# A change to a kernel

A Trainium2 kernel in Tile for eight cores. Each change is traced through the code before it is run; then its result is given, and at the end why.

## The inputs

From the reference program:

~~~python
kernel_name = 'mk_sandwich_d1_jaxref_r4_b7be8c'
~~~

The reference program's inputs, by name, type and shape, before any split over the cores:

~~~text
L0_attn_x: bfloat16 [2, 4096, 256]
L0_attn_W_in: bfloat16 [1024, 256]
L0_attn_W_x: bfloat16 [34, 512]
L0_attn_W_dt: bfloat16 [512, 1]
L0_attn_b_dt: bfloat16 [512]
L0_attn_A_log: bfloat16 [512, 16]
L0_attn_B_bias: bfloat16 [16]
L0_attn_C_bias: bfloat16 [16]
L0_attn_B_norm_w: bfloat16 [16]
L0_attn_C_norm_w: bfloat16 [16]
L0_attn_rope_freqs: bfloat16 [8]
L0_attn_D: bfloat16 [512]
L0_attn_W_out: bfloat16 [256, 512]
L0_ffn_ln1_g: bfloat16 [256]
L0_ffn_ln1_b: bfloat16 [256]
L0_ffn_w1: bfloat16 [1024, 256]
L0_ffn_b1: bfloat16 [1024]
L0_ffn_ln2_g: bfloat16 [1024]
L0_ffn_ln2_b: bfloat16 [1024]
L0_ffn_w2: bfloat16 [256, 1024]
L0_ffn_b2: bfloat16 [256]
~~~

## The kernel

This version passes the check below. Parts that the changes do not touch are left out, as marked.

~~~python
import contextlib
import numpy as np
import concourse.bass as bass
from concourse import mybir
A = mybir.AluOpType
F = mybir.ActivationFunctionType
bf = mybir.dt.bfloat16
f32 = mybir.dt.float32
i32 = mybir.dt.int32
X = mybir.AxisListType.X
ENG = mybir.EngineType
NT = 9
NC = 1088
NP = 1090
SBS = [(0, 6), (6, 9)]
HALO = [48, 24, 24, 24] + [12] * 12
DECAY = 16.7
PIECES = [(64, 576), (576, 1088), (0, 64)]
def col(t):
    return 0 if t == 0 else 64 + 128 * (t - 1)
def input_shard_spec():
    return {}
def kernel(tc, ins, outs):
    nc = tc.nc
    V, S, G, T = nc.vector, nc.scalar, nc.gpsimd, nc.tensor
# ... lines 26 to 36 left out
    P = es.enter_context(tc.sbuf_pool(name="P", bufs=1))
    DR = es.enter_context(tc.tile_pool(name="DR", bufs=1, space=bass.MemoryType.DRAM))
    QF = es.enter_context(tc.sbuf_pool(name="QF", bufs=1))
    fs = contextlib.ExitStack()
    FP = fs.enter_context(tc.sbuf_pool(name="FP", bufs=1))
    F2 = fs.enter_context(tc.sbuf_pool(name="F2", bufs=3))
    PF = fs.enter_context(tc.psum_pool(name="PF", bufs=7))
    PW = fs.enter_context(tc.psum_pool(name="PW", bufs=1))
    def mm():
        return PF.tile([128, 512], f32, name="mm", tag="mm")
    def mmb():
        return PF.tile([128, 1024], bf, name="mmb", tag="mm")
    xt = P.tile([128, NT, 256], bf, name="xt")
# ... lines 50 to 54 left out
    fl = P.tile([128, 10], f32, name="fl")
    nc.sync.dma_start(out=fl[:], in_=ftab[bass.ds(pid, 1), :, :].rearrange("o p f -> (o p) f"))
    def vec(name, n, pool=P, eng=nc.sync):
        t = pool.tile([128, n], bf, name="v_" + name)
        eng.dma_start(out=t[:], in_=ins[name][:].rearrange("(c p) -> p c", p=128))
        return t
    def bc(name, o, eng=nc.sync):
        a = ins[name][:]
        eng.dma_start(out=o, in_=a.unsqueeze(0).to_broadcast([128, a.shape[0]]))
    Alog = FP.tile([128, 4, 16], bf, name="Alog")
    nc.scalar.dma_start(out=Alog[:], in_=ins["L0_attn_A_log"][:, :].rearrange("(c p) s -> p c s", p=128))
    WinT = FP.tile([128, 2, 1024], bf, name="WinT")
    nc.scalar.dma_start_transpose(WinT[:], ins["L0_attn_W_in"][:, :])
    w1T = FP.tile([128, 2, 1024], bf, name="w1T")
    w2T = FP.tile([128, 8, 256], bf, name="w2T")
    WoT = P.tile([128, 4, 256], bf, name="WoT")
# ... lines 71 to 73 left out
    wxn = FP.tile([34, 512], bf, name="wxn")
    nc.gpsimd.dma_start(out=wxn[:], in_=ins["L0_attn_W_x"][:, :])
    wdt = FP.tile([128, 4], bf, name="wdt")
# ... lines 77 to 79 left out
    g1 = vec("L0_ffn_ln1_g", 2, FP)
    be1 = vec("L0_ffn_ln1_b", 2, FP)
    be2 = vec("L0_ffn_ln2_b", 8, FP)
    b1 = vec("L0_ffn_b1", 8, FP)
    bias32 = FP.tile([128, 32], bf, name="bias32")
    nw32 = FP.tile([128, 32], bf, name="nw32")
# ... lines 86 to 89 left out
    frq = FP.tile([128, 8], bf, name="frq")
    bc("L0_attn_rope_freqs", frq[:])
    Dd = vec("L0_attn_D", 4, FP)
    b2b = FP.tile([128, 256], bf, name="b2b")
    bc("L0_ffn_b2", b2b[:])
    ident = P.tile([128, 128], bf, name="ident")
    onesb = P.tile([128, 128], bf, name="onesb")
    V.memset(onesb[:], 1.0)
    G.affine_select(out=ident[:], in_=onesb[:], pattern=[[1, 128]], compare_op=A.is_equal, fill=0.0, base=0, channel_multiplier=-1)
    mhalf = P.tile([128, 32], f32, name="mhalf")
    V.memset(mhalf[:], -0.5)
    phalf = P.tile([128, 32], f32, name="phalf")
    V.memset(phalf[:], 0.5)
    onesf = P.tile([128, 128], f32, name="onesf")
    V.memset(onesf[:], 1.0)
    o512f = FP.tile([128, 128], f32, name="o512f")
    V.memset(o512f[:], 1.0 / 512)
    tri = FP.tile([128, 128], f32, name="tri")
    G.affine_select(out=tri[:], in_=onesf[:], pattern=[[1, 128]], compare_op=A.is_ge, fill=0.0, base=0, channel_multiplier=-1)
    ntop = FP.tile([128, 128], f32, name="ntop")
    V.memset(ntop[:], 0.0)
    V.memset(ntop[0:64, :], -1.0)
    o512 = FP.tile([128, 1], bf, name="o512")
    V.memset(o512[:], 1.0 / 512)
    xz = FP.tile([128, 256], bf, name="xz")
    V.memset(xz[:], 0.0)
    o1024 = P.tile([128, 128], bf, name="o1024")
    V.memset(o1024[:], 1.0 / 1024)
    xp = P.tile([128, 4, NP], bf, name="xp")
    sz = P.tile([128, 4, NP], bf, name="sz")
    dt16 = P.tile([128, 4, NP], bf, name="dt16")
    at = ax = QF.tile([128, 4, NP], bf, name="at", tag="qa")
    rr = QF.tile([128, 4, NP], bf, name="rr", tag="qb")
    rx = QF.tile([128, 4, NP], bf, name="rx", tag="qc")
    G.memset(dt16[:, :, NC:NP], 0.0)
    G.memset(rr[:, :, NC:NP], 0.0)
    mx = FP.tile([128, NT + 1], f32, name="mx")
    V.memset(mx[:, 0:1], 0.0)
    hl = P.tile([128, 64], f32, name="hl")
    V.memset(hl[:], 0.0)
    WxT = FP.tile([128, 4, 34], bf, name="WxT")
    WxB = FP.tile([128, 4, 2, 128], bf, name="WxB")
    wdtf = FP.tile([128, 4], f32, name="wdtf")
    bdtf = FP.tile([128, 4], f32, name="bdtf")
    def rpow(o, i, n, scale, eps, half, pool):
        t = pool.tile([128, 32], f32, name="rpt")
        V.tensor_scalar(t[:, 0:n], i, scale, eps, A.mult, A.add)
        G.tensor_tensor(o, t[:, 0:n], half[:, 0:n], A.pow)
    ms_ = tc.manual_schedule(engines={ENG.Activation, ENG.PE, ENG.Pool})
# ... lines 139 to 141 left out
    warm = PW.tile([128, 512], f32, name="warm", tag="mw")
    for _ in range(22):
        T.matmul(warm[:, 0:256], o1024[:], xz[:], start=True, stop=True)
    Ac = P.tile([128, 64], f32, name="Ac")
    S.activation(Ac[:], Alog[:].rearrange("p c s -> p (c s)"), F.Exp)
    epst = FP.tile([128, 1], f32, name="epst")
    V.memset(epst[:], 1e-5)
    S.preload_act_table(F.Sqrt)
    st = FP.tile([128, NT, 6], f32, name="st")
    mv = FP.tile([128, NT, 2], f32, name="mv")
    sd = FP.tile([128, NT], f32, name="sd")
    rs = FP.tile([128, NT], f32, name="rs")
    xnT = FP.tile([128, 2, NP], bf, name="xnT")
    V.memset(mv[:, 0, :], 1.0)
    def ln_stats(g_):
        for j in g_:
            q = 64 if j == 0 else 128
            V.bn_stats(st[0:q, j, :], xt[0:q, j, :])
            if j != g_[0]:
                i = g_[g_.index(j) - 1]
                q = 64 if i == 0 else 128
                V.bn_aggr(mv[0:q, i, :], st[0:q, i, :])
        q = 64 if g_[-1] == 0 else 128
        V.bn_aggr(mv[0:q, g_[-1], :], st[0:q, g_[-1], :])
    def ln_apply(js):
        p = mmb()
        o = 0
        for j in js:
            q = 64 if j == 0 else 128
            xn = F2.tile([128, 256], bf, name="xn")
            V.tensor_scalar(xn[0:q, :], xt[0:q, j, :], mv[0:q, j, 0:1], rs[0:q, j:j + 1], A.subtract, A.mult)
            for k in range(2):
                T.transpose(p[:, k * 512 + o:k * 512 + o + q], xn[0:q, k * 128:(k + 1) * 128], ident[0:q, 0:q])
            o += q
        pv = p[:].rearrange("p (k c) -> p k c", k=2)[:, :, 0:o]
        S.activation(xnT[:, :, col(js[0]):col(js[0]) + o], pv, F.Identity)
    def proj(e0, a, b):
        n = b - a
        r = []
        if n == 64:
            p = mm()
            for e in range(4):
                for k in range(2):
                    T.matmul(p[:, e * 64:(e + 1) * 64], WinT[:, k, (e0 + e) * 128:(e0 + e + 1) * 128], xnT[:, k, a:b], start=k == 0, stop=k == 1)
            return [p]
        for e in range(4):
            p = mm()
            for k in range(2):
                T.matmul(p[:, 0:n], WinT[:, k, (e0 + e) * 128:(e0 + e + 1) * 128], xnT[:, k, a:b], start=k == 0, stop=k == 1)
            r.append(p)
        return r
    def psilu(ps_, dst, a, b, es_=range(4)):
        if b - a == 64:
            S.activation(dst[:, :, a:b], ps_[0][:, 0:256].rearrange("p (e n) -> p e n", e=4), F.Silu)
            return
        for e in es_:
            S.activation(dst[:, e, a:b], ps_[e][:, 0:b - a], F.Silu)
    def heat(n):
        for _ in range(n):
            T.matmul(warm[:, 0:256], o1024[:], xz[:], start=True, stop=True)
    absw = FP.tile([128, 4], f32, name="absw")
    def abs_sum(w, o):
        for i in range(2):
            V.tensor_reduce(absw[:, o + i:o + i + 1], w[:, i * 1024:(i + 1) * 1024], axis=X, op=A.add, apply_absolute_value=True)
    ln_stats((1, 2, 3, 4))
    S.activation(sd[:, 1:5], mv[:, 1:5, 1], F.Sqrt, bias=epst[:])
    V.bn_stats(st[:, 5, :], xt[:, 5, :])
    V.reciprocal(rs[:, 1:5], sd[:, 1:5])
    ln_apply((1, 2, 3, 4))
    pt = mmb()
    for c in range(4):
        T.transpose(pt[:, c * 34:(c + 1) * 34], wxn[:, c * 128:(c + 1) * 128], ident[0:34, 0:34])
    heat(8)
    px0 = proj(0, *PIECES[0])
    ln_stats((5, 6, 7, 8, 0))
    S.activation(sd[:, 5:9], mv[:, 5:9, 1], F.Sqrt, bias=epst[:])
    S.activation(sd[:, 0:1], mv[:, 0:1, 1], F.Sqrt, bias=epst[:])
    S.preload_act_table(F.Silu)
    V.tensor_copy(wdtf[:], wdt[:])
    V.tensor_copy(bdtf[:], bdt[:])
    V.reciprocal(rs[:, 5:9], sd[:, 5:9])
    V.reciprocal(rs[:, 0:1], sd[:, 0:1])
    V.tensor_scalar(rs[0:64, 0:1], rs[0:64, 0:1], fl[0:64, 1:2], None, A.mult)
    psilu(px0, xp, *PIECES[0], es_=(0, 1))
    ln_apply((5, 6, 7, 8))
    ln_apply((0,))
    psilu(px0, xp, *PIECES[0], es_=(2, 3))
    V.tensor_copy(WxT[:].rearrange("p c s -> p (c s)"), pt[:, 0:136])
    V.tensor_copy(WxB[:], WxT[:, :, 32:34].unsqueeze(3).to_broadcast([128, 4, 2, 128]))
    V.tensor_scalar(Ac[:], Ac[:], -1.0, -1e-4, A.mult, A.min)
    px1 = proj(0, *PIECES[1])
    psilu(px1, xp, *PIECES[1])
    abs_sum(w2T[:].rearrange("p a b -> p (a b)"), 2)
    abs_sum(w1T[:].rearrange("p a b -> p (a b)"), 0)
    W1g = P.tile([128, 2, 1024], bf, name="W1g")
    W2c = P.tile([128, 8, 257], bf, name="W2c")
    b1p = P.tile([128, 8], f32, name="b1p")
    cbc = P.tile([128, 256], f32, name="cbc")
    m1s = P.tile([128, 2], f32, name="m1s")
    t1 = FP.tile([128, 2, 1024], bf, name="t1")
    t2 = P.tile([128, 8, 256], bf, name="t2")
    w2x = FP.tile([128, 8, 256], bf, name="w2x")
    thr = FP.tile([128, 4], f32, name="thr")
    diagD = P.tile([128, 4, 128], bf, name="diagD")
    def pw():
        return PW.tile([128, 512], f32, name="mw", tag="mw")
    def flat(t):
        return t[:].rearrange("p a b -> p (a b)")
    def tern(src, tmp, tn, idx, eng=V):
        eng.tensor_scalar(tmp, src, thr[:, 2 + idx:3 + idx], None, A.is_lt)
        eng.tensor_scalar(tn, src, thr[:, idx:idx + 1], None, A.is_gt)
        eng.tensor_tensor(tn, tn, tmp, A.subtract)
    be2b = FP.tile([128, 8, 128], bf, name="be2b")
    g2f = P.tile([128, 8], f32, name="g2f")
    Ddf = P.tile([128, 4], f32, name="Ddf")
    g1f = FP.tile([128, 2], f32, name="g1f")
    G.tensor_copy(be2b[:], be2[:].unsqueeze(2).to_broadcast([128, 8, 128]))
    psilu(proj(0, *PIECES[2]), xp, *PIECES[2])
    th = FP.tile([128, NC], f32, name="th")
    lam = P.tile([128, NC], bf, name="lam")
    acc = FP.tile([128, 8], f32, name="acc")
    frqf = FP.tile([128, 8], f32, name="frqf")
    pds = []
    for a, b in PIECES:
        pl = mm()
        for c in range(4):
            T.matmul(pl[:, 0:b - a], WxB[:, c, 1, :], xp[:, c, a:b], start=c == 0, stop=c == 3)
        S.activation(th[:, a:b], pl[:, 0:b - a], F.Tanh, scale=0.5)
        pd = mm()
        for c in range(4):
            T.matmul(pd[:, 0:b - a], WxB[:, c, 0, :], xp[:, c, a:b], start=c == 0, stop=c == 3)
        pds.append(pd)
    for i, (a, b) in enumerate(PIECES):
        for c in range(4):
            S.activation(dt16[:, c, a:b], pds[i][:, 0:b - a], F.Softplus, scale=wdtf[:, c:c + 1], bias=bdtf[:, c:c + 1], **({"accum_out": acc[:, i * 4 + c:i * 4 + c + 1]} if i < 2 else {}))
    S.activation(frqf[:], frq[:], F.Softplus)
    p = pw()
    T.matmul(p[:, 0:4], onesf[:], absw[:], start=True, stop=True)
    V.tensor_copy(Ddf[:], Dd[:])
    V.tensor_copy(g1f[:], g1[:])
    V.tensor_reduce(m1s[:], p[:, 0:4].rearrange("p (a b) -> p a b", b=2), axis=X, op=A.add)
    V.tensor_scalar(m1s[:], m1s[:], 1.0 / 262144, 1e-5, A.mult, A.max)
    V.tensor_scalar(thr[:, 0:2], m1s[:], 0.5, None, A.mult)
    V.tensor_scalar(thr[:, 2:4], m1s[:], -0.5, None, A.mult)
    V.tensor_scalar(g2f[:], g2[:], m1s[:, 1:2], None, A.mult)
    V.memset(W2c[:, :, 256:257], 1.0)
    tern(flat(w2T)[:, 0:1024], flat(w2x)[:, 0:1024], flat(t2)[:, 0:1024], 1, G)
    V.tensor_scalar(lam[:], th[:], 0.5, 0.5, A.mult, A.add)
    V.tensor_tensor(lam[:, 64:65], lam[:, 64:65], fl[:, 0:1], A.max)
    RT = P.tile([128, NT, 34], bf, name="RT")
    bn = FP.tile([128, NT, 32], f32, name="bn")
    sq = FP.tile([128, NT, 32], f32, name="sq")
    ms = FP.tile([128, 2 * NT], f32, name="ms")
    r2 = FP.tile([128, 2 * NT], f32, name="r2")
    ps = mm()
    for j in range(NT):
        for c in range(4):
            T.matmul(ps[:, j * 32:j * 32 + 32], xp[:, c, col(j):col(j) + 128], WxT[:, c, 0:32], start=c == 0, stop=c == 3)
    V.tensor_tensor(bn[:], ps[:, 0:NT * 32].rearrange("p (j s) -> p j s", s=32), bias32[:].unsqueeze(1).to_broadcast([128, NT, 32]), A.add)
    V.tensor_tensor(sq[:], bn[:], bn[:], A.mult)
    V.tensor_reduce(ms[:], sq[:].rearrange("p j (b s) -> p (j b) s", b=2), axis=X, op=A.add)
    rpow(r2[:], ms[:], 2 * NT, 1.0 / 16, float(np.finfo(np.float32).eps), mhalf, F2)
    V.tensor_tensor(bn[:], bn[:], nw32[:].unsqueeze(1).to_broadcast([128, NT, 32]), A.mult)
    lb = lam[:].unsqueeze(1)
    def products(a, b, la, lz, eng):
        eng.tensor_tensor(at[:, :, a:b], dt16[:, :, a:b], lb[:, :, a:b].to_broadcast([128, 4, b - a]), A.mult)
        eng.tensor_tensor(rr[:, :, a:b], dt16[:, :, a:b], at[:, :, a:b], A.subtract)
    def products2(a, b, la, lz, eng):
        eng.tensor_tensor(rx[:, :, la:lz], rr[:, :, la + 1:lz + 1], xp[:, :, la:lz], A.mult)
        eng.tensor_tensor(ax[:, :, a:b], at[:, :, a:b], xp[:, :, a:b], A.mult)
    for i in range(2):
        tern(w1T[:, i, :], W1g[:, i, :], t1[:, i, :], 0)
    for k in range(2):
        V.tensor_scalar(W1g[:, k, :], t1[:, k, :], g1f[:, k:k + 1], None, A.mult)
    tern(flat(w2T)[:, 1024:2048], flat(w2x)[:, 1024:2048], flat(t2)[:, 1024:2048], 1)
    products(64, 576, 64, 575, V)
    accr = FP.tile([128, 1], f32, name="accr")
    V.tensor_reduce(accr[:], acc[:], axis=X, op=A.add)
    ptot = mm()
    T.matmul(ptot[:, 0:1], o512f[:], accr[:], start=True, stop=True)
    tot = P.tile([128, 1], f32, name="tot")
    V.tensor_copy(tot[:], ptot[:, 0:1])
    tots = P.tile([128, 8, 1], f32, name="tots")
    with tc.collective(replica_groups=[list(range(8))], shared_outs=[tots[:]], sems=1) as cc:
        (recv,) = cc.sems
        inc = cc.remote_dma_broadcast_einops(tots[:], tot[:], remote_sem=recv, repeat="R p f -> S p R f")
        cc.wait_inc(recv, inc, acquire=[tots[:]])
    win = FP.tile([128, 3, 4], f32, name="win")
    wa = FP.tile([128, 4, 16], f32, name="wa")
    worst = FP.tile([128, 1], f32, name="worst")
    isbad = FP.tile([128, 1], f32, name="isbad")
    badi = P.tile([1, 1], i32, name="badi")
    Av = Ac[:].rearrange("p (c s) -> p c s", s=16)
    for i, (h, s0, s1) in enumerate(((48, 0, 1), (24, 1, 4), (12, 4, 16))):
        V.tensor_reduce(win[:, i, :], dt16[:, :, 64 - h:64], axis=X, op=A.add)
        V.tensor_tensor(wa[:, :, s0:s1], Av[:, :, s0:s1], win[:, i, :].unsqueeze(2).to_broadcast([128, 4, s1 - s0]), A.mult)
    V.tensor_reduce(worst[:], wa[:].rearrange("p c s -> p (c s)"), axis=X, op=A.max)
    V.tensor_scalar(isbad[:], worst[:], -DECAY, fl[:, 1:2], A.is_gt, A.mult)
    pbad = mm()
    T.matmul(pbad[0:1, 0:1], onesf[:, 0:1], isbad[:], start=True, stop=True)
    V.tensor_copy(badi[:], pbad[0:1, 0:1])
    pm = mm()
    for j in list(range(1, NT)) + [0]:
        for c in range(4):
            T.matmul(pm[:, j:j + 1], dt16[:, c, col(j):col(j) + 128], o512[:], start=c == 0, stop=c == 3)
    md = FP.tile([128, NT], f32, name="md")
    V.tensor_scalar(frqf[:], frqf[:], float(1 / (2 * np.pi)), None, A.mult)
    V.tensor_copy(md[:], pm[:, 0:NT])
    V.tensor_tensor_scan(mx[:, 1:NT], onesf[:, 0:NT - 1], md[:, 1:NT], 0.0, A.mult, A.add)
    pc = PW.tile([128, 512], f32, name="mw", tag="mw")
    T.matmul(pc[:, 0:NT], tri[:], md[:], start=True, stop=False)
    T.matmul(pc[:, 1:NT], onesf[:], mx[:, 0:NT - 1], start=False, stop=False)
    T.matmul(pc[:, 0:1], ntop[:], md[:, 0:1], start=False, stop=True)
    pz0 = proj(4, *PIECES[0])
    psilu(pz0, sz, *PIECES[0])
    pz1 = proj(4, *PIECES[1])
    psilu(pz1, sz, *PIECES[1])
    products2(64, 576, 64, 575, V)
    products(0, 64, 0, 64, V)
    products2(0, 64, 0, 64, V)
    MG = float(1.5 * 2 ** 23)
    dg = P.tile([128, NT, 17, 128], bf, name="dg")
    md_.__exit__(None, None, None)
    def exact_state():
        FB = ff.enter_context(tc.sbuf_pool(name="FB", bufs=1))
        G_ = FB.tile([128, 64], f32, name="fG")
        cum0 = FB.tile([128, 1], f32, name="fcum")
        first = FB.tile([128, 1], f32, name="ffirst")
# ... lines 370 to 373 left out
        with tc.For_i(0, (me % 4) * 16, 1) as i:
            B1 = 65
            xb = FB.tile([128, 256], bf, name="fx")
            nc.sync.dma_start(out=xb[0:B1, :], in_=x[bass.ds(nc.s_assert_within((me - me % 4) * 1024 + i * 64, 0, 7104), B1), :])
            fst = FB.tile([128, 6], f32, name="fst")
            fmv = FB.tile([128, 2], f32, name="fmv")
            fr = FB.tile([128, 1], f32, name="fr")
            V.bn_stats(fst[0:B1, :], xb[0:B1, :])
            V.bn_aggr(fmv[0:B1, :], fst[0:B1, :])
            S.activation(fr[0:B1, :], fmv[0:B1, 1:2], F.Sqrt, bias=epst[0:B1, :])
            V.reciprocal(fr[0:B1, :], fr[0:B1, :])
            fxn = FB.tile([128, 256], bf, name="fxn")
            V.tensor_scalar(fxn[0:B1, :], xb[0:B1, :], fmv[0:B1, 0:1], fr[0:B1, :], A.subtract, A.mult)
            p = mmb()
            for k in range(2):
                T.transpose(p[:, k * 128:k * 128 + B1], fxn[0:B1, k * 128:(k + 1) * 128], ident[0:B1, 0:B1])
            fxT = FB.tile([128, 2, 128], bf, name="fxT")
            V.tensor_copy(fxT[:, :, 0:B1], p[:, 0:256].rearrange("p (k c) -> p k c", k=2)[:, :, 0:B1])
            p = mm()
            for e in range(4):
                for k in range(2):
                    T.matmul(p[:, e * 128:e * 128 + B1], WinT[:, k, e * 128:(e + 1) * 128], fxT[:, k, 0:B1], start=k == 0, stop=k == 1)
            fxp = FB.tile([128, 4, 128], bf, name="fxp")
            S.activation(fxp[:, :, 0:B1], p[:].rearrange("p (e n) -> p e n", e=4)[:, :, 0:B1], F.Silu)
            p = mm()
            for h in range(2):
                for c in range(4):
                    T.matmul(p[:, h * 128:h * 128 + B1], WxB[:, c, h, :], fxp[:, c, 0:B1], start=c == 0, stop=c == 3)
            fla = FB.tile([128, 128], f32, name="fla")
            S.activation(fla[:, 0:B1], p[:, 128:128 + B1], F.Tanh, scale=0.5)
            V.tensor_scalar(fla[:, 0:B1], fla[:, 0:B1], 0.5, 0.5, A.mult, A.add)
            V.tensor_tensor(fla[:, 0:1], fla[:, 0:1], first[:], A.max)
            V.memset(first[:], 0.0)
            fdt = FB.tile([128, 4, 128], bf, name="fdt")
            for c in range(4):
                S.activation(fdt[:, c, 0:B1], p[:, 0:B1], F.Softplus, scale=wdtf[:, c:c + 1], bias=bdtf[:, c:c + 1])
            fat = FB.tile([128, 4, 128], bf, name="fat")
            frr = FB.tile([128, 4, 128], bf, name="frr")
            V.tensor_tensor(fat[:, :, 0:B1], fdt[:, :, 0:B1], fla[:, 0:B1].unsqueeze(1).to_broadcast([128, 4, B1]), A.mult)
            V.tensor_tensor(frr[:, :, 0:B1], fdt[:, :, 0:B1], fat[:, :, 0:B1], A.subtract)
            V.tensor_tensor(fat[:, :, 0:64], fat[:, :, 0:64], fxp[:, :, 0:64], A.mult)
            frx = FB.tile([128, 4, 64], bf, name="frx")
            V.tensor_tensor(frx[:], frr[:, :, 1:65], fxp[:, :, 0:64], A.mult)
            p = mm()
            for c in range(4):
                T.matmul(p[0:64, c * 128:(c + 1) * 128], fat[:, c, 0:64], ident[:], start=True, stop=False)
                T.matmul(p[0:64, c * 128:(c + 1) * 128], frx[:, c, :], ident[:], start=False, stop=True)
            fwT = FB.tile([64, 512], bf, name="fwT")
            S.activation(fwT[:], p[0:64, :], F.Identity)
            p = mm()
            for c in range(4):
                T.matmul(p[0:64, 0:16], fxp[:, c, 0:64], WxT[:, c, 0:16], start=c == 0, stop=c == 3)
            for c in range(4):
                T.matmul(p[0:64, 16:17], fdt[:, c, 0:64], o512[:], start=c == 0, stop=c == 3)
            fmd = FB.tile([64, 1], f32, name="fmd")
            V.tensor_copy(fmd[:], p[0:64, 16:17])
            fb = FB.tile([64, 16], f32, name="fb")
            V.tensor_tensor(fb[:], p[0:64, 0:16], bias32[0:64, 0:16], A.add)
            p = mm()
            T.matmul(p[0:64, 0:1], tri[0:64, 0:64], fmd[:], start=True, stop=True)
            T.matmul(p[:, 1:2], onesf[0:64, :], fmd[:], start=True, stop=True)
            fcu = FB.tile([64, 1], f32, name="fcu")
            V.tensor_tensor(fcu[:], p[0:64, 0:1], cum0[0:64, :], A.add)
            V.tensor_tensor(cum0[:], cum0[:], p[:, 1:2], A.add)
            fsq = FB.tile([64, 16], f32, name="fsq")
            fms = FB.tile([64, 1], f32, name="fms")
# ... lines 440 to 444 left out
            fan = FB.tile([64, 2, 8], f32, name="fan")
            fkk = FB.tile([64, 2, 8], f32, name="fkk")
            fsc = FB.tile([64, 2, 8], f32, name="fsc")
            V.tensor_scalar(fan[:, 0], frqf[0:64, :], fcu[:], None, A.mult)
            V.tensor_scalar(fan[:, 1], fan[:, 0], 0.25, None, A.add)
            V.tensor_scalar(fkk[:], fan[:], MG, MG, A.add, A.subtract)
            V.tensor_tensor(fan[:], fan[:], fkk[:], A.subtract)
            S.activation(fsc[:], fan[:], F.Sin, scale=float(2 * np.pi * (1 - 2e-7)))
            fq = [FB.tile([64, 8], f32, name=f"fq{t}") for t in range(4)]
            f2 = fb[:].rearrange("p (s t) -> p s t", t=2)
# ... lines 455 to 458 left out
            fR = FB.tile([64, 16], bf, name="fR")
            fo = fR[:].rearrange("p (s t) -> p s t", t=2)
            V.tensor_tensor(fo[:, :, 0], fq[0][:], fq[1][:], A.subtract)
            V.tensor_tensor(fo[:, :, 1], fq[2][:], fq[3][:], A.add)
            fdg = FB.tile([64, 16, 64], bf, name="fdg")
            G.affine_select(out=fdg[:], in_=fR[:].unsqueeze(2).to_broadcast([64, 16, 64]), pattern=[[0, 16], [1, 64]], compare_op=A.is_equal, fill=0.0, base=0, channel_multiplier=-1)
            for c in range(4):
                fg = FB.tile([128, 16, 64], bf, name="fg")
                for h in range(2):
                    p = mm()
                    for s in range(8):
                        k = c * 16 + h * 8 + s
                        T.matmul(p[:, s * 64:(s + 1) * 64], fwT[:, c * 128:(c + 1) * 128], fdg[:, h * 8 + s, :], start=True, stop=True)
                        fE = FB.tile([128, 64], f32, name="fE")
                        S.activation(fE[:], fdt[:, c, 0:64], F.Exp, scale=Ac[:, k:k + 1])
                        V.tensor_tensor_scan(fg[:, h * 8 + s, :], fE[:], p[:, s * 64:(s + 1) * 64], G_[:, k:k + 1], A.mult, A.add)
                V.tensor_copy(G_[:, c * 16:(c + 1) * 16], fg[:, :, 63])
# ... lines 476 to 484 left out
    pmk = FP.tile([128, 8], f32, name="pmk")
    V.tensor_tensor(pmk[:], fl[:, 2:10], tots[:].rearrange("p r o -> p (r o)"), A.mult)
    off = FP.tile([128, 1], f32, name="off")
    V.tensor_reduce(off[:], pmk[:], axis=X, op=A.add)
    ang = FP.tile([128, 2, NT, 8], f32, name="ang")
    kk = FP.tile([128, 2, NT, 8], f32, name="kk")
    V.scalar_tensor_tensor(ang[:, 0], pc[:, 0:NT].unsqueeze(2).to_broadcast([128, NT, 8]), off[:], frqf[:].unsqueeze(1).to_broadcast([128, NT, 8]), A.add, A.mult)
    V.tensor_scalar(ang[:, 1], ang[:, 0], 0.25, None, A.add)
    V.tensor_scalar(kk[:], ang[:], MG, MG, A.add, A.subtract)
    V.tensor_tensor(ang[:], ang[:], kk[:], A.subtract)
    wT = P.tile([128, NT, 512], bf, name="wT")
    rT = P.tile([128, NT, 512], bf, name="rT")
    def wt(j, p):
        q = 64 if j == 0 else 128
        js = slice(col(j), col(j) + q)
        for c in range(4):
            T.matmul(p[0:q, c * 128:(c + 1) * 128], ax[:, c, js], ident[:], start=True, stop=False)
            T.matmul(p[0:q, c * 128:(c + 1) * 128], rx[:, c, js], ident[:], start=False, stop=True)
        S.activation(wT[0:q, j, :], p[0:q, :], F.Identity)
    def rt(js, p):
        for i, j in enumerate(js):
            for c in range(4):
                T.transpose(p[:, i * 512 + c * 128:i * 512 + (c + 1) * 128], rx[:, c, col(j):col(j) + 128], ident[:])
        S.activation(rT[:, js[0]:js[0] + len(js), :].rearrange("p j d -> p (j d)"), p[:, 0:len(js) * 512], F.Identity)
    for j in (1, 2, 3):
        wt(j, mm())
    sc = FP.tile([128, 2, NT, 8], f32, name="sc")
    S.activation(sc[:], ang[:], F.Sin, scale=float(2 * np.pi * (1 - 2e-7)))
    cb1 = mm()
    for m in range(8):
        for k in range(2):
            T.matmul(cb1[:, m:m + 1], t1[:, k, m * 128:(m + 1) * 128], be1[:, k:k + 1], start=k == 0, stop=k == 1)
    for m in range(8):
        T.matmul(cb1[:, 256:512], be2b[:, m, :], t2[:, m, :], start=m == 0, stop=m == 7)
    V.scalar_tensor_tensor(b1p[:], cb1[:, 0:8], m1s[:, 0:1], b1[:], A.mult, A.add)
    V.scalar_tensor_tensor(cbc[:], cb1[:, 256:512], m1s[:, 1:2], b2b[:], A.mult, A.add)
    bv = bn[:].rearrange("p j (b s) -> p (j b) s", b=2)
    V.tensor_tensor(bv, bv, r2[:].unsqueeze(2).to_broadcast([128, 2 * NT, 16]), A.mult)
    cb = FP.tile([128, NT, 16], f32, name="cb")
    V.scalar_tensor_tensor(cb[:], bn[:, :, 0:16], -1.0, bn[:, :, 16:32], A.mult, A.mult)
    m1 = FP.tile([128, NT, 2, 8], f32, name="m1")
    m2 = FP.tile([128, NT, 2, 8], f32, name="m2")
    m3 = FP.tile([128, NT, 2, 8], f32, name="m3")
    m4 = FP.tile([128, NT, 2, 8], f32, name="m4")
    bq = bn[:].rearrange("p j (b s t) -> p j b s t", b=2, t=2)
    ev, od = bq[:, :, :, :, 0], bq[:, :, :, :, 1]
    cs = sc[:, 1].unsqueeze(2).to_broadcast([128, NT, 2, 8])
    sn = sc[:, 0].unsqueeze(2).to_broadcast([128, NT, 2, 8])
    rB = RT[:, :, 0:16].rearrange("p j (s t) -> p j s t", t=2)
    rC = RT[:, :, 17:33].rearrange("p j (s t) -> p j s t", t=2)
    V.tensor_tensor(m1[:], ev, cs, A.mult)
    V.tensor_tensor(m2[:], od, sn, A.mult)
    V.tensor_tensor(m3[:], ev, sn, A.mult)
    V.tensor_tensor(m4[:], od, cs, A.mult)
    V.tensor_tensor(rB[:, :, :, 0], m1[:, :, 0], m2[:, :, 0], A.subtract)
    V.tensor_tensor(rB[:, :, :, 1], m3[:, :, 0], m4[:, :, 0], A.add)
    V.tensor_tensor(rC[:, :, :, 0], m1[:, :, 1], m2[:, :, 1], A.subtract)
    V.tensor_tensor(rC[:, :, :, 1], m3[:, :, 1], m4[:, :, 1], A.add)
    products(576, 705, 575, 704, V)
    products2(576, 705, 575, 704, V)
    def diag(j, s0, s1):
        G.affine_select(out=dg[:, j, s0:s1, :], in_=RT[:, j, s0:s1].unsqueeze(2).to_broadcast([128, s1 - s0, 128]), pattern=[[0, s1 - s0], [1, 128]], compare_op=A.is_equal, fill=0.0, base=0, channel_multiplier=-1)
    for s0 in (0, 2):
        for j in (0, 1, 2):
            V.tensor_tensor(dg[:, j, s0:s0 + 2, :], ident[:].unsqueeze(1).to_broadcast([128, 2, 128]), RT[:, j, s0:s0 + 2].unsqueeze(2).to_broadcast([128, 2, 128]), A.mult)
        for j in (3, 4, 5):
            diag(j, s0, s0 + 2)
    cbr = FP.tile([128, NT], f32, name="cbr")
    V.tensor_reduce(cbr[:], cb[:], axis=X, op=A.add)
    V.tensor_copy(RT[:, :, 16], cbr[:])
    cdr = DR.tile([16, 1024], bf, name="cdr")
    ct = FP.tile([16, 1024], bf, name="ct")
    p = mmb()
    for j in range(8):
        T.transpose(p[0:16, j * 128:(j + 1) * 128], RT[:, j + 1, 17:33], ident[:])
    V.tensor_copy(ct[:], p[0:16, :])
    nc.sync.dma_start(out=cdr[:, :], in_=ct[:])
# ... lines 562 to 564 left out
    for j in (4, 5, 0):
        wt(j, mm())
    md_.__exit__(None, None, None)
    fs.close()
    Q = es.enter_context(tc.sbuf_pool(name="Q", bufs=1, reuse_waits="tile"))
    R2 = es.enter_context(tc.sbuf_pool(name="R2", bufs=2, reuse_waits="tile"))
    R3 = es.enter_context(tc.sbuf_pool(name="R3", bufs=3, reuse_waits="tile"))
    PV = es.enter_context(tc.psum_pool(name="PV", bufs=2, reuse_waits="tile"))
    PY = es.enter_context(tc.psum_pool(name="PY", bufs=1, reuse_waits="tile"))
    PS = es.enter_context(tc.psum_pool(name="PS", bufs=2, reuse_waits="tile"))
    W0 = col(SBS[0][1])
    def banks(a, b):
        r = []
        while a < b:
            e = min(b, (a // 512 + 1) * 512)
            r.append((a, e))
            a = e
        return r
    YG = [None, None]
    class Block:
        def __init__(self, bi):
            self.bi = bi
            t0, t1 = SBS[bi]
            self.t0, self.t1 = t0, t1
            self.c0, self.c1 = col(t0), col(t1)
            self.n = self.c1 - self.c0
            self.m0 = 64 if bi == 0 else 0
            self.nm = self.n - self.m0
            self.ta = max(t0, 1)
            self.Cb = {}
            self.ys = [None] * 4
            self.gs = {}
            self.es = {}
            self.made = 0
        def load_c(self, s0):
            c = self.Cb[s0] = R2.tile([128, 4, W0 - 64], bf, name="Cb", bufs=5)
            a = self.c0 + self.m0 - 64
            nc.sync.dma_start(out=c[:, :, 0:self.nm], in_=cdr[s0:s0 + 4, a:a + self.nm].unsqueeze(0).to_broadcast([128, 4, self.nm]))
        def accumulate(self, i):
            c, s0 = i // 4, (i % 4) * 4
            nm, m0, c0 = self.nm, self.m0, self.c0
            if s0 == 0:
                y = self.ys[c] = PY.tile([128, 1024], f32, name="y")
                for a, b in banks(0, nm):
                    T.matmul(y[:, a:b], diagD[:, c, :], xp[:, c, c0 + m0 + a:c0 + m0 + b], start=True, stop=False)
                for j in range(self.ta, self.t1):
                    a = col(j) - c0 - m0
                    T.matmul(y[:, a:a + 128], rT[:, j, c * 128:(c + 1) * 128], dg[:, j, 16, :], start=False, stop=False)
            y, g = self.ys[c], self.gs.pop(i)
# ... lines 614 to 616 left out
            if s0 == 12:
                V.tensor_tensor(YG[self.bi][:, c, 0:nm], y[:, 0:nm], sz[:, c, c0 + m0:self.c1], A.mult)
        def decay(self, k):
            bi, n = self.bi, self.n
            for t in range(self.made, min(k + 1 + (0 if bi == 0 else 3), 64)):
                b0 = 64 - HALO[t % 16] if bi == 0 else 0
                if bi == 0:
                    E = R3.tile([128, W0], f32, name="E")
                else:
                    E = R3.tile([128, n], f32, name="E1", bufs=5)
                S.activation(E[:, b0:n], dt16[:, t // 16, self.c0 + b0:self.c1], F.Exp, scale=Ac[:, t:t + 1])
                self.es[t] = E
                self.made = t + 1
            return self.es.pop(k)
        def group(self, i, mid, slot):
            bi, n, m0, c0 = self.bi, self.n, self.m0, self.c0
            c, s0 = i // 4, (i % 4) * 4
            cs_ = slice(c * 128, (c + 1) * 128)
            vo = 64 if bi == 0 else 0
            if c == 0:
                self.load_c(s0)
            g = self.gs[i] = R3.tile([128, 4, W0], bf, name="g")
            for s in range(s0, s0 + 4):
                k = c * 16 + s
                b0 = 64 - HALO[s] if bi == 0 else 0
                v = PV.tile([128, 1024], f32, name="v")
                if bi == 0:
                    T.matmul(v[:, vo + b0:vo + 64], wT[0:64, 0, cs_], dg[0:64, 0, s, b0:64], start=True, stop=True)
                for j in range(self.ta, self.t1):
                    a = col(j) - c0 + vo
                    T.matmul(v[:, a:a + 128], wT[:, j, cs_], dg[:, j, s, :], start=True, stop=True)
                E = self.decay(k)
                V.tensor_tensor_scan(g[:, s - s0, b0:n], E[:, b0:n], v[:, vo + b0:vo + n], hl[:, k:k + 1], A.mult, A.add)
# ... lines 650 to 652 left out
            if bi == 0:
                V.tensor_copy(hl[:, c * 16 + s0:c * 16 + s0 + 4], g[:, :, n - 1])
            eng = V if (bi, i) == (len(SBS) - 1, 15) else G
            eng.tensor_tensor(g[:, :, m0:n], g[:, :, m0:n], self.Cb[s0][:, :, 0:self.nm], A.mult)
    def tail(bi):
        yg = YG[bi]
        t0, t1 = SBS[bi]
# ... lines 660 to 663 left out
        def small(name, *shape):
            return R2.tile([128] + list(shape), f32, name=name)
        def mm():
            return PS.tile([128, 512], f32, name="mm", tag="mm")
        xu = QF.tile([128, 2, N0, 256], f32, name="xu", tag="qb")
        x1, u = xu[:, 0], xu[:, 1]
        xm = QF.tile([128, 2, N0 * 256], bf, name="xm", tag="qc")
# ... lines 671 to 699 left out
        xns = R2.tile([128, N0, 256], bf, name="xns", bufs=1)
# ... lines 701 to 704 left out
        for j0 in range(0, nt, 4):
            j1 = min(j0 + 4, nt)
            p = PS.tile([128, 1024], bf, name="mmb", tag="mm")
# ... lines 708 to 715 left out
        a = QF.tile([128, 8, N0 * 128], bf, name="a", tag="qa")
# ... lines 717 to 727 left out
        sm = R2.tile([128, 10, N0], f32, name="sm")
        jk = R2.tile([128, 128], bf, name="jk")
# ... lines 730 to 748 left out
        N = slice(0, nt)
# ... lines 750 to 761 left out
        if bi == 0:
            every = DR.tile([8, nt, 128, 256], bf, name=f"every{bi}")
# ... lines 764 to 766 left out
        with tc.collective(replica_groups=[list(range(8))], shared_outs=[every[:] if bi == 0 else dst], sems=1) as cc:
            (recv,) = cc.sems
            cc.remote_dma_broadcast_einops(dst, mine[:, 0:nt, :], remote_sem=recv, repeat="R p j d -> S p R j d")
            for _ in range(4):
                yield
            cc.wait_inc(recv, 16, acquire=[every[:] if bi == 0 else dst])
        if bi == 0:
            nc.sync.dma_start(out=out.rearrange("(r j p) d -> r (j p d)", r=8, p=128)[:, (t0 - 1) * 32768:(t1 - 1) * 32768], in_=every[:].rearrange("r j p d -> r (j p d)"))
# ... lines 775 to 778 left out
    def l_diag():
        for c in range(4):
            S.activation(diagD[:, c, :], ident[:], F.Identity, scale=Ddf[:, c:c + 1])
    def l_w2():
        for m in range(8):
            S.activation(t2[:, m, :], t2[:, m, :], F.Identity, scale=g2f[:, m:m + 1])
    nmw = P.tile([128, 256], bf, name="nmw")
    def l_mean():
        p = PS.tile([128, 512], f32, name="mm", tag="mm")
        for m in range(8):
            T.matmul(p[:, 0:256], o1024[:], t2[:, m, :], start=m == 0, stop=m == 7)
        S.activation(nmw[:], p[:, 0:256], F.Identity, scale=-1.0)
    def l_w2c(m):
        p = PS.tile([128, 512], f32, name="mm", tag="mm")
        for i in range(2):
            T.matmul(p[:, i * 256:(i + 1) * 256], ident[:], t2[:, m + i, :], start=True, stop=False)
            T.matmul(p[:, i * 256:(i + 1) * 256], ident[:], nmw[:], start=False, stop=True)
        S.activation(W2c[:, m:m + 2, 0:256], p[:].rearrange("p (a b) -> p a b", a=2), F.Identity)
    def mmq(dt_=f32):
        return PS.tile([128, 512 if dt_ is f32 else 1024], dt_, name="mmq", tag="mm")
# ... lines 799 to 806 left out
    def late_mul(out, x0, x1):
        return lambda: G.tensor_tensor(out, x0, x1, A.mult)
# ... lines 809 to 812 left out
        prod.append(lambda hs=hs: G.tensor_tensor(rr[:, hs, e0 + 1:e1], dt16[:, hs, e0 + 1:e1], at[:, hs, e0 + 1:e1], A.subtract))
# ... lines 814 to 824 left out
    YG[0] = Q.tile([128, 4, col(SBS[0][1]) - 64], bf, name="yg0")
    YG[1] = Q.tile([128, 4, NC - col(SBS[1][0])], bf, name="yg1")
    with contextlib.nullcontext():
        side = [iter(())]
        def slot():
            next(side[0], None)
        for q in range(32):
            blk, i = blocks[q // 16], q % 16
            def mid():
                if q >= 2:
                    blocks[(q - 2) // 16].accumulate((q - 2) % 16)
                if q == 17:
                    side[0] = tail(0)
# ... lines 838 to 851 left out
~~~

## The check

Each version is built for the chip and then run in the instruction-level simulator with its race detector on. The run must end, and the outputs must be finite and agree with the reference within bounds. A version can fail by a data race, a semaphore race, a deadlock, NaN or inf, wrong values, a read of memory that it has not written, or a refusal by the build. The simulator fills memory that was never written with NaN and refuses most reads of bytes that still belong to an earlier tile. Tile gives a tile its slot at its first write; tiles of one tag take their slots in the order in which the code first writes them, while other ready work may be reordered; a deadlock over slots is found when the kernel is built. The race detector takes semaphore waits and drains, with what follows from them, as order. Queue order serves between TensorE's matmuls and transposes, except in the row-tile case below; on another engine it does not order a compute instruction's write after an earlier compute instruction's read, whatever the distance. It also counts as data races, when nothing orders them, two engines on one PSUM bank and 32-partition quadrant, reads included; two matmuls from different row tiles of one tiling mode into one bank and quadrant; and two Pool instructions in which different Q7 cores both read or both write the same 16 partitions, the cores being counted from each operand's start partition. A wait on an engine's compute instruction covers its earlier compute instructions. Most reads of SBUF or PSUM bytes last written under another tensor's name are refused, padding included.

## Change 1, to the kernel above

~~~diff
--- before.py
+++ after.py
@@ -197,8 +197,9 @@
         for e in es_:
             S.activation(dst[:, e, a:b], ps_[e][:, 0:b - a], F.Silu)
     def heat(n):
+        w = mm()
         for _ in range(n):
-            T.matmul(warm[:, 0:256], o1024[:], xz[:], start=True, stop=True)
+            T.matmul(w[:, 0:256], o1024[:], xz[:], start=True, stop=True)
     absw = FP.tile([128, 4], f32, name="absw")
     def abs_sum(w, o):
         for i in range(2):
@@ -261,8 +262,19 @@
     lam = P.tile([128, NC], bf, name="lam")
     acc = FP.tile([128, 8], f32, name="acc")
     frqf = FP.tile([128, 8], f32, name="frqf")
-    pds = []
-    for a, b in PIECES:
+    RT = P.tile([128, NT, 34], bf, name="RT")
+    bn = FP.tile([128, NT, 32], f32, name="bn")
+    sq = FP.tile([128, NT, 32], f32, name="sq")
+    ms = FP.tile([128, 2 * NT], f32, name="ms")
+    r2 = FP.tile([128, 2 * NT], f32, name="r2")
+    lb = lam[:].unsqueeze(1)
+    def products(a, b, la, lz, eng):
+        eng.tensor_tensor(at[:, :, a:b], dt16[:, :, a:b], lb[:, :, a:b].to_broadcast([128, 4, b - a]), A.mult)
+        eng.tensor_tensor(rr[:, :, a:b], dt16[:, :, a:b], at[:, :, a:b], A.subtract)
+    def products2(a, b, la, lz, eng):
+        eng.tensor_tensor(rx[:, :, la:lz], rr[:, :, la + 1:lz + 1], xp[:, :, la:lz], A.mult)
+        eng.tensor_tensor(ax[:, :, a:b], at[:, :, a:b], xp[:, :, a:b], A.mult)
+    def gates(k, a, b):
         pl = mm()
         for c in range(4):
             T.matmul(pl[:, 0:b - a], WxB[:, c, 1, :], xp[:, c, a:b], start=c == 0, stop=c == 3)
@@ -270,15 +282,12 @@
         pd = mm()
         for c in range(4):
             T.matmul(pd[:, 0:b - a], WxB[:, c, 0, :], xp[:, c, a:b], start=c == 0, stop=c == 3)
-        pds.append(pd)
-    for i, (a, b) in enumerate(PIECES):
-        for c in range(4):
-            S.activation(dt16[:, c, a:b], pds[i][:, 0:b - a], F.Softplus, scale=wdtf[:, c:c + 1], bias=bdtf[:, c:c + 1], **({"accum_out": acc[:, i * 4 + c:i * 4 + c + 1]} if i < 2 else {}))
-    S.activation(frqf[:], frq[:], F.Softplus)
+        return pd
+    pds = [gates(0, *PIECES[0])]
+    V.tensor_copy(Ddf[:], Dd[:])
+    V.tensor_copy(g1f[:], g1[:])
     p = pw()
     T.matmul(p[:, 0:4], onesf[:], absw[:], start=True, stop=True)
-    V.tensor_copy(Ddf[:], Dd[:])
-    V.tensor_copy(g1f[:], g1[:])
     V.tensor_reduce(m1s[:], p[:, 0:4].rearrange("p (a b) -> p a b", b=2), axis=X, op=A.add)
     V.tensor_scalar(m1s[:], m1s[:], 1.0 / 262144, 1e-5, A.mult, A.max)
     V.tensor_scalar(thr[:, 0:2], m1s[:], 0.5, None, A.mult)
@@ -286,39 +295,39 @@
     V.tensor_scalar(g2f[:], g2[:], m1s[:, 1:2], None, A.mult)
     V.memset(W2c[:, :, 256:257], 1.0)
     tern(flat(w2T)[:, 0:1024], flat(w2x)[:, 0:1024], flat(t2)[:, 0:1024], 1, G)
-    V.tensor_scalar(lam[:], th[:], 0.5, 0.5, A.mult, A.add)
+    V.tensor_scalar(lam[:, 64:576], th[:, 64:576], 0.5, 0.5, A.mult, A.add)
     V.tensor_tensor(lam[:, 64:65], lam[:, 64:65], fl[:, 0:1], A.max)
-    RT = P.tile([128, NT, 34], bf, name="RT")
-    bn = FP.tile([128, NT, 32], f32, name="bn")
-    sq = FP.tile([128, NT, 32], f32, name="sq")
-    ms = FP.tile([128, 2 * NT], f32, name="ms")
-    r2 = FP.tile([128, 2 * NT], f32, name="r2")
+    pds.append(gates(1, *PIECES[1]))
+    pds.append(gates(2, *PIECES[2]))
+    for i, (a, b) in enumerate(PIECES):
+        for c in range(4):
+            S.activation(dt16[:, c, a:b], pds[i][:, 0:b - a], F.Softplus, scale=wdtf[:, c:c + 1], bias=bdtf[:, c:c + 1], **({"accum_out": acc[:, i * 4 + c:i * 4 + c + 1]} if i < 2 else {}))
+    S.activation(frqf[:], frq[:], F.Softplus)
     ps = mm()
     for j in range(NT):
         for c in range(4):
             T.matmul(ps[:, j * 32:j * 32 + 32], xp[:, c, col(j):col(j) + 128], WxT[:, c, 0:32], start=c == 0, stop=c == 3)
+    tern(w1T[:, 0, :], W1g[:, 0, :], t1[:, 0, :], 0)
+    V.tensor_scalar(lam[:, 576:NC], th[:, 576:NC], 0.5, 0.5, A.mult, A.add)
+    V.tensor_scalar(lam[:, 0:64], th[:, 0:64], 0.5, 0.5, A.mult, A.add)
     V.tensor_tensor(bn[:], ps[:, 0:NT * 32].rearrange("p (j s) -> p j s", s=32), bias32[:].unsqueeze(1).to_broadcast([128, NT, 32]), A.add)
     V.tensor_tensor(sq[:], bn[:], bn[:], A.mult)
     V.tensor_reduce(ms[:], sq[:].rearrange("p j (b s) -> p (j b) s", b=2), axis=X, op=A.add)
     rpow(r2[:], ms[:], 2 * NT, 1.0 / 16, float(np.finfo(np.float32).eps), mhalf, F2)
     V.tensor_tensor(bn[:], bn[:], nw32[:].unsqueeze(1).to_broadcast([128, NT, 32]), A.mult)
-    lb = lam[:].unsqueeze(1)
-    def products(a, b, la, lz, eng):
-        eng.tensor_tensor(at[:, :, a:b], dt16[:, :, a:b], lb[:, :, a:b].to_broadcast([128, 4, b - a]), A.mult)
-        eng.tensor_tensor(rr[:, :, a:b], dt16[:, :, a:b], at[:, :, a:b], A.subtract)
-    def products2(a, b, la, lz, eng):
-        eng.tensor_tensor(rx[:, :, la:lz], rr[:, :, la + 1:lz + 1], xp[:, :, la:lz], A.mult)
-        eng.tensor_tensor(ax[:, :, a:b], at[:, :, a:b], xp[:, :, a:b], A.mult)
-    for i in range(2):
-        tern(w1T[:, i, :], W1g[:, i, :], t1[:, i, :], 0)
-    for k in range(2):
-        V.tensor_scalar(W1g[:, k, :], t1[:, k, :], g1f[:, k:k + 1], None, A.mult)
-    tern(flat(w2T)[:, 1024:2048], flat(w2x)[:, 1024:2048], flat(t2)[:, 1024:2048], 1)
+    pz = proj(4, *PIECES[0])
+    tern(w1T[:, 1, :], W1g[:, 1, :], t1[:, 1, :], 0)
     products(64, 576, 64, 575, V)
+    products2(64, 576, 64, 575, V)
+    heat(60)
     accr = FP.tile([128, 1], f32, name="accr")
     V.tensor_reduce(accr[:], acc[:], axis=X, op=A.add)
-    ptot = mm()
+    ptot = PW.tile([128, 512], f32, name="mw", tag="mw")
     T.matmul(ptot[:, 0:1], o512f[:], accr[:], start=True, stop=True)
+    pm = ptot[:, 64:64 + NT]
+    for j in list(range(1, NT)) + [0]:
+        for c in range(4):
+            T.matmul(pm[:, j:j + 1], dt16[:, c, col(j):col(j) + 128], o512[:], start=c == 0, stop=c == 3)
     tot = P.tile([128, 1], f32, name="tot")
     V.tensor_copy(tot[:], ptot[:, 0:1])
     tots = P.tile([128, 8, 1], f32, name="tots")
@@ -340,25 +349,20 @@
     pbad = mm()
     T.matmul(pbad[0:1, 0:1], onesf[:, 0:1], isbad[:], start=True, stop=True)
     V.tensor_copy(badi[:], pbad[0:1, 0:1])
-    pm = mm()
-    for j in list(range(1, NT)) + [0]:
-        for c in range(4):
-            T.matmul(pm[:, j:j + 1], dt16[:, c, col(j):col(j) + 128], o512[:], start=c == 0, stop=c == 3)
     md = FP.tile([128, NT], f32, name="md")
     V.tensor_scalar(frqf[:], frqf[:], float(1 / (2 * np.pi)), None, A.mult)
-    V.tensor_copy(md[:], pm[:, 0:NT])
+    V.tensor_copy(md[:], pm)
     V.tensor_tensor_scan(mx[:, 1:NT], onesf[:, 0:NT - 1], md[:, 1:NT], 0.0, A.mult, A.add)
     pc = PW.tile([128, 512], f32, name="mw", tag="mw")
     T.matmul(pc[:, 0:NT], tri[:], md[:], start=True, stop=False)
     T.matmul(pc[:, 1:NT], onesf[:], mx[:, 0:NT - 1], start=False, stop=False)
     T.matmul(pc[:, 0:1], ntop[:], md[:, 0:1], start=False, stop=True)
-    pz0 = proj(4, *PIECES[0])
-    psilu(pz0, sz, *PIECES[0])
-    pz1 = proj(4, *PIECES[1])
-    psilu(pz1, sz, *PIECES[1])
-    products2(64, 576, 64, 575, V)
+    products(576, 705, 575, 704, G)
+    products2(576, 705, 575, 704, G)
+    psilu(pz, sz, *PIECES[0])
     products(0, 64, 0, 64, V)
     products2(0, 64, 0, 64, V)
+    tern(flat(w2T)[:, 1024:2048], flat(w2x)[:, 1024:2048], flat(t2)[:, 1024:2048], 1)
     MG = float(1.5 * 2 ** 23)
     dg = P.tile([128, NT, 17, 128], bf, name="dg")
     md_.__exit__(None, None, None)
@@ -506,18 +510,18 @@
             for c in range(4):
                 T.transpose(p[:, i * 512 + c * 128:i * 512 + (c + 1) * 128], rx[:, c, col(j):col(j) + 128], ident[:])
         S.activation(rT[:, js[0]:js[0] + len(js), :].rearrange("p j d -> p (j d)"), p[:, 0:len(js) * 512], F.Identity)
+    sc = FP.tile([128, 2, NT, 8], f32, name="sc")
+    S.preload_act_table(F.Sin)
     for j in (1, 2, 3):
         wt(j, mm())
-    sc = FP.tile([128, 2, NT, 8], f32, name="sc")
     S.activation(sc[:], ang[:], F.Sin, scale=float(2 * np.pi * (1 - 2e-7)))
+    psilu(proj(4, *PIECES[1]), sz, *PIECES[1])
     cb1 = mm()
     for m in range(8):
         for k in range(2):
             T.matmul(cb1[:, m:m + 1], t1[:, k, m * 128:(m + 1) * 128], be1[:, k:k + 1], start=k == 0, stop=k == 1)
     for m in range(8):
         T.matmul(cb1[:, 256:512], be2b[:, m, :], t2[:, m, :], start=m == 0, stop=m == 7)
-    V.scalar_tensor_tensor(b1p[:], cb1[:, 0:8], m1s[:, 0:1], b1[:], A.mult, A.add)
-    V.scalar_tensor_tensor(cbc[:], cb1[:, 256:512], m1s[:, 1:2], b2b[:], A.mult, A.add)
     bv = bn[:].rearrange("p j (b s) -> p (j b) s", b=2)
     V.tensor_tensor(bv, bv, r2[:].unsqueeze(2).to_broadcast([128, 2 * NT, 16]), A.mult)
     cb = FP.tile([128, NT, 16], f32, name="cb")
@@ -540,8 +544,6 @@
     V.tensor_tensor(rB[:, :, :, 1], m3[:, :, 0], m4[:, :, 0], A.add)
     V.tensor_tensor(rC[:, :, :, 0], m1[:, :, 1], m2[:, :, 1], A.subtract)
     V.tensor_tensor(rC[:, :, :, 1], m3[:, :, 1], m4[:, :, 1], A.add)
-    products(576, 705, 575, 704, V)
-    products2(576, 705, 575, 704, V)
     def diag(j, s0, s1):
         G.affine_select(out=dg[:, j, s0:s1, :], in_=RT[:, j, s0:s1].unsqueeze(2).to_broadcast([128, s1 - s0, 128]), pattern=[[0, s1 - s0], [1, 128]], compare_op=A.is_equal, fill=0.0, base=0, channel_multiplier=-1)
     for s0 in (0, 2):
@@ -549,6 +551,10 @@
             V.tensor_tensor(dg[:, j, s0:s0 + 2, :], ident[:].unsqueeze(1).to_broadcast([128, 2, 128]), RT[:, j, s0:s0 + 2].unsqueeze(2).to_broadcast([128, 2, 128]), A.mult)
         for j in (3, 4, 5):
             diag(j, s0, s0 + 2)
+    V.scalar_tensor_tensor(b1p[:], cb1[:, 0:8], m1s[:, 0:1], b1[:], A.mult, A.add)
+    V.scalar_tensor_tensor(cbc[:], cb1[:, 256:512], m1s[:, 1:2], b2b[:], A.mult, A.add)
+    for k in range(2):
+        V.tensor_scalar(W1g[:, k, :], t1[:, k, :], g1f[:, k:k + 1], None, A.mult)
     cbr = FP.tile([128, NT], f32, name="cbr")
     V.tensor_reduce(cbr[:], cb[:], axis=X, op=A.add)
     V.tensor_copy(RT[:, :, 16], cbr[:])
~~~

### Trace

1. Hunks in order.
 - `heat` writes a fresh `w = mm()` (PF, tag "mm", 7 banks) in place of `warm` (PW, tag "mw").
 - `RT`, `bn`, `sq`, `ms`, `r2`, `lb`, `products`, `products2` are defined earlier, and the loop body becomes `gates`.
 - `gates(0)` precedes the absw sum and thresholds. `gates(1)`, `gates(2)` and the Softplus loop follow.
 - `lam` is written in three column ranges.
 - The w1T ternaries are split around `ps` and `pz`. The W1g scaling moves to after `diag`, and the second w2T ternary moves to after `products2(0, 64, ...)`.
 - `products2(64, 576)` moves up and `heat(60)` is added.
 - `ptot` goes to PW "mw", and `pm` becomes columns 64:73 of that bank.
 - `products`/`products2` for 576:705 move from V to G.
 - The sz projection for piece 1 moves after the Sin activation, and a Sin table preload is added.
 - `b1p` and `cbc` move later.

2. `heat` and slots. In `heat(8)` the tiles by first write are: ln_apply p, pt, w, px0 four times, which is 7; then two more ln_apply tiles. Does a tile that is never read block its slot? Only PE writes it, so its release hangs on its own matmuls, which need `o1024` and `xz`, both memset earlier. Under strict rotation the ninth tile takes pt's slot, freed by `V.tensor_copy(WxT[:]...)`. That copy needs only pt, and the V work before it (the xn scalings) needs neither the ninth tile nor a later one. No cycle arises. `warm` now ends with the 22 early matmuls, so `pw()` gets its bank sooner.

3. Slots through the middle, from pl0: the seven tiles pl0, pd0, pl1, pd1, pl2, pd2 and ps, then pz (four tiles), w and pbad, which reuse freed slots. The Tanh calls free pl0, pl1 and pl2, and the Softplus calls free pd0, pd1 and pd2. ACT issues all of these before `psilu(pz, ...)`, and none needs pz. w needs Tanh 2. pbad needs the Softplus of piece 2. After that the three `wt` tiles reuse freed slots: ps is freed by the bn add on V, and pz's tiles by `psilu(pz, sz, *PIECES[0])`, which precedes the `wt` activations on ACT. The four tiles of piece 1 follow, and cb1 takes a slot freed by then, such as the one freed by wt(1)'s activation. Every release precedes its need on its own queue, so no deadlock shows.

4. Does V wait on something that waits on V? Ahead of `gates(1)`, V needs th for 64:576 (ACT, from gates(0)) and p from `pw()`, whose operand `absw` V wrote earlier. PE's p matmul waits on that absw and on `onesf`, both written earlier on V, and for the slot of `warm`, which ends with the 22 early matmuls. The later lam pieces wait for the other Tanh calls, which precede Softplus on ACT. This closes.

5. Coverage of `lam`. The writes are 64:576, 576:1088 (NC) and 0:64, all of 1088. `V.tensor_tensor(lam[:, 64:65], ..., fl[:, 0:1], A.max)` follows the first. `products(64, 576)` reads the first range, G's products reads 576:705 of the second, and `products(0, 64)` reads the third. Each is written earlier in program order, so Tile orders the reads.

6. `products2` boundaries. V for 64:576 writes rx[64:575] from rr[65:576], and rr 64:576 was written just before. G writes at and rr 576:705, then rx[575:704] from rr[576:705] and xp[575:704]. V for 0:64 writes rx[0:64] from rr[1:65]; rr column 64 comes from the first call. The two engines' columns are disjoint: at 64:576 against 576:705, rx up to 574 against 575 upward. Consumers: `wt(j)` for 1, 2, 3 reads 64:448; `wt(4)` reads rx 448:576, including 575 from G; `wt(5)` reads 576:704. All come later in code.

7. Are these ops legal on G? All operands are SBUF bf16 starting at partition 0. `late_mul` already gives G a multiply, `rr` subtraction appears among the late work, and a broadcast input already goes to G in `G.tensor_copy(be2b[:], ...)`. The Trainium skill's GPSIMD page warns that consecutive Pool instructions do not synchronise different cores. Here every operand starts at partition 0, so core k reads the 16 partitions that core k wrote, and Tile tracks the dependency as well. No hazard arises.

8. `ptot` and `pm` in one bank. PE writes column 0 with start and stop, then columns 65 to 72 and 64 in groups of four. The Trainium skill's PSUM page says that `first_mm` clears bits over the bank and not the data. Column 0 is complete by then, so its sum stands. Each pm group finishes all four c before the next j starts, so no open group loses its bits.

9. Could `V.tensor_copy(tot[:], ptot[:, 0:1])` collide with the pm matmuls, different columns of one bank? The copy comes after them in code and Tile serializes two engines on one bank within a tensor. The same tile carries both accesses, so the copy waits for pm's last matmul. dt16 is complete for 0:1088 by then, since all three Softplus pieces precede it.

10. PW reuse: `pw()` p is read by the m1s reduction, then ptot takes the bank, then pc. pc's first write waits for the md copy, the last reader of ptot, and its operand is md itself, so no cycle. pc lives on into `ang` as before.

11. Late moves. W1g serves as ternary scratch until the scaling after `diag`; no printed read lies between, and t1 and g1f live in FP until `fs.close()` below. t2's second half is written on V before cb1's matmuls in code. cb1 is now read after the dg products on V; those need RT and ident, not cb1's slot. The following `p = mmb()` transposes need RT column data that V writes, and V's cb1 reads precede only `cbr`. PE waits there without V waiting on PE beyond cb1.

12. Piece 1 of sz now runs after `exact_state`. WinT and xnT are in FP and still open, and the printed part of `exact_state` writes neither. sz 576:1088 is written before accumulate multiplies by it. Piece 2 of sz was never computed before either; reads start at c0 + m0 = 64.

13. The Sin preload precedes Identity activations. The Trainium skill puts copy and identity in every table set, and a load is placed before a function that needs another one, so the following Silu is served.

14. Space: the moved tiles keep pool and shape, so there is no growth in SBUF; PSUM stays 7 + 1 banks. Parts of lines 562–564 and of `exact_state` are unseen and decide nothing here.

15. Weighing. No fault was found. The riskiest new access is pm sharing ptot's bank with the copy to tot; program order plus same-bank serialization within the one tile closes it, and the completed column keeps its data. Slot order and the G and V split also hold. The forecast is a pass.

Verdict before the run: it passes the check (chance of passing: 84 in 100).

### Result

The version passed the check.

## Why change 1 passed

A near version deadlocked:

~~~text
concourse.bass_interp.DeadlockException: Deadlock detected!
Tile mw_408 (needed by I-409, InstMatmult from kernel.py::289) is waiting for a slot of tag 'mw' (without tag= or offset=, a tile's tag is its name) of pool 'PW' (bufs=1); all of that tag's slots are held by warm_203.
If the tiles on a line above must be live at the same time, raise bufs= for their tag or give some of them another tag.
Core 0, ins I-410, InstTensorReduce from kernel.py::290 deadlocked waiting for instruction I-409, InstMatmult from kernel.py::289 to complete in instruction I-410
[cut]
~~~

From that version to this one:

~~~diff
--- before.py
+++ after.py
@@ -198,6 +198,7 @@
             S.activation(dst[:, e, a:b], ps_[e][:, 0:b - a], F.Silu)
     def heat(n):
+        w = mm()
         for _ in range(n):
-            T.matmul(warm[:, 0:256], o1024[:], xz[:], start=True, stop=True)
+            T.matmul(w[:, 0:256], o1024[:], xz[:], start=True, stop=True)
     absw = FP.tile([128, 4], f32, name="absw")
     def abs_sum(w, o):
@@ -360,5 +361,4 @@
     products2(576, 705, 575, 704, G)
     psilu(pz, sz, *PIECES[0])
-    pz = proj(4, *PIECES[1])
     products(0, 64, 0, 64, V)
     products2(0, 64, 0, 64, V)
@@ -516,5 +516,5 @@
         wt(j, mm())
     S.activation(sc[:], ang[:], F.Sin, scale=float(2 * np.pi * (1 - 2e-7)))
-    psilu(pz, sz, *PIECES[1])
+    psilu(proj(4, *PIECES[1]), sz, *PIECES[1])
     cb1 = mm()
     for m in range(8):
~~~

The place that could most easily have broken is the one bank of tag "mw" in `PW` (bufs=1). A new tile there gets the slot only when the earlier tile's last access is past.

In the near version `heat` still wrote `warm[:, 0:256]`. With this change `heat(60)` stands after `p = pw()` in the code, so `warm` has a matmul later than the `mw` tile that must replace it. The message says so: `mw_408`, needed by matmul I-409, waits while the slot is held by `warm_203`, and I-410, the InstTensorReduce on V, waits for I-409. `warm` is released only after `heat(60)`, which the PE's order puts behind I-409, so the wait is circular. That `heat(60)` is the holder's last access is read from the code; the message names only the tile.

`w = mm()` moves the matmuls of `heat` to `PF`'s "mm" tag, so `warm`'s last access is the loop of 22 matmuls, long before `pw()`. The successors `p`, `ptot` and `pc` then follow in turn, each after the last reader of the one before.

In the kernel before the change, `heat(8)` was the only printed call and preceded `pw()`, which protected it.

The moved `proj(4, *PIECES[1])` also differs between the versions; whether it alone would deadlock is not run. The rule comes from the message and the stated slot behaviour.

On a chip. No chip run of this version is shown, and a pass in the simulator leaves that open.

The trace in hindsight. The forecast was right. Step 2 decided it: `warm` now ends with the 22 early matmuls, so `pw()` can take the bank; it called that "sooner" and did not say that `heat(60)` after `pw()` would otherwise close a cycle. Step 10 followed p, ptot and pc through the same slot. Step 3 covered the other differing line: by its count the four tiles of piece 1 take slots 2 to 5 behind w and pbad, after `psilu(pz, sz, *PIECES[0])`.

Step 3's count leaves out the `mm()` and `mmb()` tiles of `exact_state`, whose call is not printed, so which slots the tiles after pbad take is not established. Step 11 is inexact in "V's cb1 reads precede only `cbr`": the two `W1g` scalings stand between them, and they need no PE result. Step 12 holds: the first block reads `sz` from c0 + m0 = 64 and the second from col(6) = 704, so no printed read of `sz` touches columns 0 to 63.

The result settles the doubt over slots, and the one over the G and V split for the simulator only.

To carry over. When a helper that writes a long-lived PSUM tile is called again later in the code, and `manual_schedule` fixes the order of its engine, check whether a tile of the same tag in a bufs=1 pool is first written on that engine in between: the old tile then keeps the slot past the point where the new one needs it.
